# Source and timing of the layer-1 row square sums on the Activation engine, and the matching wait in the product matmuls

A Trainium2 kernel in raw Bass, reviewed for correctness before it was run.

## The reference

~~~python
import numpy as np
import jax
import jax.numpy as jnp
def _softmax(x, axis=-1):
    return jax.nn.softmax(x, axis=axis)
def _gelu(x):
    return jax.nn.gelu(x, approximate=True)
def _silu(x):
    return jax.nn.silu(x)
def _sigmoid(x):
    return jax.nn.sigmoid(x)
def _layernorm(x, axis=-1, eps=1e-05):
    m = jnp.mean(x, axis=axis, keepdims=True)
    v = jnp.var(x, axis=axis, keepdims=True)
    return (x - m) / jnp.sqrt(v + eps)
def _scatter_add(tgt, idx, src, axis=0):
    return tgt.at[idx].add(src)
def _segment_sum(src, seg, n):
    return jax.ops.segment_sum(src, seg, n)
kernel_name = 'mk_gnn_preln_d4_gnn_r16_d1814d'
def setup_inputs(seed: int=0):
    np.random.seed(seed)
    _w = jnp.asarray
    def _rec_inputs():
        import jax
        import jax.numpy as jnp
        _gk = jax.random.key(seed)
        x = -2.574e-06 + 0.06228 * jax.random.normal(jax.random.fold_in(_gk, 1), (6250, 256), jnp.float32)
        _s = jax.random.randint(jax.random.fold_in(_gk, 2), (50000,), 0, 6250, jnp.int32)
        _d = jax.random.randint(jax.random.fold_in(_gk, 3), (50000,), 0, 6250, jnp.int32)
        _loop = jnp.arange(6250, dtype=jnp.int32)
        src = jnp.concatenate([_s, _d, _loop])
        dst = jnp.concatenate([_d, _s, _loop])
        _o = jnp.argsort(dst, stable=True)
        src = src[_o]
        dst = dst[_o]
        edge_weight = jax.random.uniform(jax.random.fold_in(_gk, 13), (106250,), jnp.float32, 0.0, 0.999998)
        return (x, src, dst, edge_weight)
    x, src, dst, edge_weight = _rec_inputs()
    def _L0_gnn_setup():
        import jax, jax.numpy as jnp
        import numpy as np
        MIN_NORM = 1e-15
        BALL_EPS = 1e-05
        C = 1.0
        N_NODES, N_EDGES, D_IN, D_OUT = (2500, 20000, 256, 256)
        def _sqnorm(x):
            return jnp.sum(x * x, axis=-1, keepdims=True)
        def _norm(x):
            return jnp.maximum(jnp.sqrt(_sqnorm(x)), MIN_NORM)
        def _artanh(x):
            return jnp.arctanh(jnp.clip(x, -1.0 + 1e-07, 1.0 - 1e-07))
        def _lam(x, c):
            return jnp.maximum(2.0 / jnp.maximum(1.0 - c * _sqnorm(x), MIN_NORM), MIN_NORM)
        def mobius_add(x, y, c):
            x2, y2 = (_sqnorm(x), _sqnorm(y))
            xy = jnp.sum(x * y, axis=-1, keepdims=True)
            num = (1.0 + 2.0 * c * xy + c * y2) * x + (1.0 - c * x2) * y
            den = 1.0 + 2.0 * c * xy + c * c * x2 * y2
            return num / jnp.maximum(den, MIN_NORM)
        def expmap0(u, c):
            sc = jnp.sqrt(c)
            un = _norm(u)
            return jnp.tanh(sc * un) * u / (sc * un)
        def logmap0(p, c):
            sc = jnp.sqrt(c)
            pn = _norm(p)
            return _artanh(sc * pn) * p / (sc * pn)
        def expmap(u, base, c):
            sc = jnp.sqrt(c)
            un = _norm(u)
            second = jnp.tanh(sc * _lam(base, c) * un / 2.0) * u / (sc * un)
            return mobius_add(base, second, c)
        def logmap(p, base, c):
            sub = mobius_add(-base, p, c)
            sn = _norm(sub)
            sc = jnp.sqrt(c)
            return 2.0 / (sc * _lam(base, c)) * _artanh(sc * sn) * sub / sn
        def mobius_matvec(W, x, c):
            sc = jnp.sqrt(c)
            xn = _norm(x)
            mx = x @ W.T
            mxn = _norm(mx)
            res = jnp.tanh(mxn / xn * _artanh(sc * xn)) * mx / (mxn * sc)
            is_zero = jnp.all(mx == 0.0, axis=-1, keepdims=True)
            return jnp.where(is_zero, jnp.zeros_like(res), res)
        def project(x, c):
            n = _norm(x)
            maxn = (1.0 - BALL_EPS) / jnp.sqrt(c)
            return jnp.where(n > maxn, x / n * maxn, x)
        key = jax.random.key(seed)
        k1, k2, k3, k4, k5 = jax.random.split(key, 5)
        x_tan = 0.2 * jax.random.normal(k1, (N_NODES, D_IN), jnp.float32)
        x = project(expmap0(x_tan, C), C)
        bound = 0.05 * float(np.sqrt(6.0 / (D_IN + D_OUT)))
        weight = jax.random.uniform(k2, (D_OUT, D_IN), jnp.float32, -bound, bound)
        bias = 0.01 * jax.random.normal(k3, (D_OUT,), jnp.float32)
        edge_index = jax.random.randint(k4, (2, N_EDGES), 0, N_NODES, dtype=jnp.int32)
        edge_weight = jax.random.uniform(k5, (N_EDGES,), jnp.float32)
        return {'x': x, 'weight': weight, 'bias': bias, 'edge_index': edge_index, 'edge_weight': edge_weight}
    _L0_gnn_all = _L0_gnn_setup()
    _L0_gnn_in = {k: v for k, v in _L0_gnn_all.items() if k in ('weight', 'bias')}
    del _L0_gnn_all
    def _L1_gnn_setup():
        import jax, jax.numpy as jnp
        import numpy as np
        N_NODES = 625
        N_EDGES = 20000
        D_IN = 256
        D_OUT = 256
        MAX_NORM = 0.95
        def _expmap0(u):
            un = jnp.linalg.norm(u, axis=-1, keepdims=True)
            un_c = jnp.maximum(un, 1e-15)
            return jnp.tanh(un_c) * u / un_c
        key = jax.random.key(seed)
        ks = jax.random.split(key, 7)
        x = jax.random.normal(ks[0], (N_NODES, D_IN), dtype=jnp.float32)
        edge_index = jax.random.randint(ks[1], (2, N_EDGES), 0, N_NODES, dtype=jnp.int64)
        W = jax.random.normal(ks[2], (D_OUT, D_IN), dtype=jnp.float32) * (1.0 / np.sqrt(D_IN))
        b = jax.random.normal(ks[3], (D_OUT,), dtype=jnp.float32) * 0.02
        mag_w = jax.random.normal(ks[4], (1, D_IN), dtype=jnp.float32) * 0.02
        mag_b = jax.random.normal(ks[5], (1,), dtype=jnp.float32) * 0.02
        attn_w = jax.random.normal(ks[6], (1, 2 * D_OUT), dtype=jnp.float32) * (1.0 / np.sqrt(2 * D_OUT))
        return {'x': x, 'edge_index': edge_index, 'W': W, 'b': b, 'mag_w': mag_w, 'mag_b': mag_b, 'attn_w': attn_w}
    _L1_gnn_all = _L1_gnn_setup()
    _L1_gnn_in = {k: v for k, v in _L1_gnn_all.items() if k in ('W', 'b', 'mag_w', 'mag_b', 'attn_w')}
    del _L1_gnn_all
    def _L2_gnn_setup():
        import jax, jax.numpy as jnp
        import numpy as np
        N_NODES = 6250
        N_EDGES = 200000
        D_IN = 256
        D_OUT = 256
        ALPHA = 0.2
        key = jax.random.key(seed)
        k1, k2, k3, k4 = jax.random.split(key, 4)
        inp = jax.random.normal(k1, (N_NODES, D_IN), dtype=jnp.float32)
        edge = jax.random.randint(k2, (2, N_EDGES), 0, N_NODES, dtype=jnp.int64)
        W = jax.random.normal(k3, (D_IN, D_OUT), dtype=jnp.float32) * (1.414 * np.sqrt(2.0 / (D_IN + D_OUT)))
        a = jax.random.normal(k4, (1, 2 * D_OUT), dtype=jnp.float32) * (1.414 * np.sqrt(2.0 / (1 + 2 * D_OUT)))
        return {'input': inp, 'edge': edge, 'W': W, 'a': a}
    _L2_gnn_all = _L2_gnn_setup()
    _L2_gnn_in = {k: v for k, v in _L2_gnn_all.items() if k in ('W', 'a')}
    del _L2_gnn_all
    def _L3_gnn_setup():
        import jax, jax.numpy as jnp
        import numpy as np
        N_NODES = 6250
        N_EDGES = 100000
        D_IN = 256
        D_OUT = 256
        key = jax.random.key(seed)
        k1, k2, k3, k4, k5 = jax.random.split(key, 5)
        feat = jax.random.normal(k1, (N_NODES, D_IN), dtype=jnp.float32)
        src = jax.random.randint(k2, (N_EDGES,), 0, N_NODES, dtype=jnp.int32)
        dst = jax.random.randint(k3, (N_EDGES,), 0, N_NODES, dtype=jnp.int32)
        gain = float(np.sqrt(2.0))
        limit = gain * float(np.sqrt(6.0 / (D_IN + D_OUT)))
        w_neigh = jax.random.uniform(k4, (D_OUT, D_IN), minval=-limit, maxval=limit, dtype=jnp.float32)
        w_self = jax.random.uniform(k5, (D_OUT, D_IN), minval=-limit, maxval=limit, dtype=jnp.float32)
        b_self = jnp.zeros((D_OUT,), dtype=jnp.float32)
        return {'feat': feat, 'src': src, 'dst': dst, 'w_neigh': w_neigh, 'w_self': w_self, 'b_self': b_self}
    _L3_gnn_all = _L3_gnn_setup()
    _L3_gnn_in = {k: v for k, v in _L3_gnn_all.items() if k in ('w_neigh', 'w_self', 'b_self')}
    del _L3_gnn_all
    return {'x': x, 'src': src, 'dst': dst, 'edge_weight': edge_weight, 'L0_gnn_weight': _L0_gnn_in['weight'], 'L0_gnn_bias': _L0_gnn_in['bias'], 'L1_gnn_W': _L1_gnn_in['W'], 'L1_gnn_b': _L1_gnn_in['b'], 'L1_gnn_mag_w': _L1_gnn_in['mag_w'], 'L1_gnn_mag_b': _L1_gnn_in['mag_b'], 'L1_gnn_attn_w': _L1_gnn_in['attn_w'], 'L2_gnn_W': _L2_gnn_in['W'], 'L2_gnn_a': _L2_gnn_in['a'], 'L3_gnn_w_neigh': _L3_gnn_in['w_neigh'], 'L3_gnn_w_self': _L3_gnn_in['w_self'], 'L3_gnn_b_self': _L3_gnn_in['b_self']}
def reference(x, src, dst, edge_weight, L0_gnn_weight, L0_gnn_bias, L1_gnn_W, L1_gnn_b, L1_gnn_mag_w, L1_gnn_mag_b, L1_gnn_attn_w, L2_gnn_W, L2_gnn_a, L3_gnn_w_neigh, L3_gnn_w_self, L3_gnn_b_self):
    import jax
    import jax.numpy as jnp
    def _L0_gnn_ref(x, weight, bias, edge_index, edge_weight):
        import jax, jax.numpy as jnp
        import numpy as np
        MIN_NORM = 1e-15
        BALL_EPS = 1e-05
        C = 1.0
        N_NODES, N_EDGES, D_IN, D_OUT = (2500, 20000, 256, 256)
        def _sqnorm(x):
            return jnp.sum(x * x, axis=-1, keepdims=True)
        def _norm(x):
            return jnp.maximum(jnp.sqrt(_sqnorm(x)), MIN_NORM)
        def _artanh(x):
            return jnp.arctanh(jnp.clip(x, -1.0 + 1e-07, 1.0 - 1e-07))
        def _lam(x, c):
            return jnp.maximum(2.0 / jnp.maximum(1.0 - c * _sqnorm(x), MIN_NORM), MIN_NORM)
        def mobius_add(x, y, c):
            x2, y2 = (_sqnorm(x), _sqnorm(y))
            xy = jnp.sum(x * y, axis=-1, keepdims=True)
            num = (1.0 + 2.0 * c * xy + c * y2) * x + (1.0 - c * x2) * y
            den = 1.0 + 2.0 * c * xy + c * c * x2 * y2
            return num / jnp.maximum(den, MIN_NORM)
        def expmap0(u, c):
            sc = jnp.sqrt(c)
            un = _norm(u)
            return jnp.tanh(sc * un) * u / (sc * un)
        def logmap0(p, c):
            sc = jnp.sqrt(c)
            pn = _norm(p)
            return _artanh(sc * pn) * p / (sc * pn)
        def expmap(u, base, c):
            sc = jnp.sqrt(c)
            un = _norm(u)
            second = jnp.tanh(sc * _lam(base, c) * un / 2.0) * u / (sc * un)
            return mobius_add(base, second, c)
        def logmap(p, base, c):
            sub = mobius_add(-base, p, c)
            sn = _norm(sub)
            sc = jnp.sqrt(c)
            return 2.0 / (sc * _lam(base, c)) * _artanh(sc * sn) * sub / sn
        def mobius_matvec(W, x, c):
            sc = jnp.sqrt(c)
            xn = _norm(x)
            mx = x @ W.T
            mxn = _norm(mx)
            res = jnp.tanh(mxn / xn * _artanh(sc * xn)) * mx / (mxn * sc)
            is_zero = jnp.all(mx == 0.0, axis=-1, keepdims=True)
            return jnp.where(is_zero, jnp.zeros_like(res), res)
        def project(x, c):
            n = _norm(x)
            maxn = (1.0 - BALL_EPS) / jnp.sqrt(c)
            return jnp.where(n > maxn, x / n * maxn, x)
        c = jnp.float32(C)
        N = x.shape[0]
        src, dst = (edge_index[0], edge_index[1])
        x_src = x[src]
        x_dst = x[dst]
        msg = logmap(x_src, x_dst, c)
        msg = msg * edge_weight[:, None]
        agg = jax.ops.segment_sum(msg, dst, num_segments=N)
        u = expmap(agg, x, c)
        h = mobius_matvec(weight, u, c)
        b_ball = expmap0(jnp.broadcast_to(bias, h.shape), c)
        h = mobius_add(h, b_ball, c)
        h_tan = jax.nn.relu(logmap0(h, c))
        h = expmap0(h_tan, c)
        return project(h, c)
    def _L1_gnn_ref(x, edge_index, W, b, mag_w, mag_b, attn_w):
        import jax, jax.numpy as jnp
        import numpy as np
        N_NODES = 625
        N_EDGES = 20000
        D_IN = 256
        D_OUT = 256
        MAX_NORM = 0.95
        def _expmap0(u):
            un = jnp.linalg.norm(u, axis=-1, keepdims=True)
            un_c = jnp.maximum(un, 1e-15)
            return jnp.tanh(un_c) * u / un_c
        N = x.shape[0]
        F_out = W.shape[0]
        h_raw = x @ W.T + b
        h_dir = h_raw / jnp.maximum(jnp.linalg.norm(h_raw, axis=-1, keepdims=True), 1e-12)
        h_mag = jax.nn.sigmoid(x @ mag_w.T + mag_b) * 1.5
        h = h_dir * h_mag
        src, tgt = (edge_index[0], edge_index[1])
        h_src = h[src]
        h_tgt = h[tgt]
        a_s, a_t = (attn_w[0, :F_out], attn_w[0, F_out:])
        scores = h_src @ a_s + h_tgt @ a_t
        mx = jnp.maximum(jax.ops.segment_max(scores, tgt, num_segments=N), -1000000000.0)
        ex = jnp.exp(scores - mx[tgt])
        se = jax.ops.segment_sum(ex, tgt, num_segments=N)
        attn_weights = ex / (se[tgt] + 1e-10)
        agg = jax.ops.segment_sum(h_src * attn_weights[:, None], tgt, num_segments=N)
        h_combined = h + agg
        h_poincare = _expmap0(h_combined)
        norms = jnp.linalg.norm(h_poincare, axis=1, keepdims=True)
        return jnp.where(norms > MAX_NORM, h_poincare * (MAX_NORM / (norms + 1e-08)), h_poincare)
    def _L2_gnn_ref(input, edge, W, a):
        import jax, jax.numpy as jnp
        import numpy as np
        N_NODES = 6250
        N_EDGES = 200000
        D_IN = 256
        D_OUT = 256
        ALPHA = 0.2
        N = input.shape[0]
        F_out = W.shape[1]
        src, dst = (edge[0], edge[1])
        h = input @ W
        a1, a2 = (a[0, :F_out], a[0, F_out:])
        score_src = h @ a1
        score_dst = h @ a2
        edge_e = jnp.exp(-jax.nn.leaky_relu(score_src[src] + score_dst[dst], negative_slope=ALPHA))
        e_rowsum = jax.ops.segment_sum(edge_e, src, num_segments=N)
        h_prime = jax.ops.segment_sum(edge_e[:, None] * h[dst], src, num_segments=N)
        h_prime = h_prime / e_rowsum[:, None]
        return jax.nn.elu(h_prime)
    def _L3_gnn_ref(feat, src, dst, w_neigh, w_self, b_self):
        import jax, jax.numpy as jnp
        import numpy as np
        N_NODES = 6250
        N_EDGES = 100000
        D_IN = 256
        D_OUT = 256
        n = feat.shape[0]
        summed = jax.ops.segment_sum(feat[src], dst, num_segments=n)
        deg = jax.ops.segment_sum(jnp.ones_like(dst, dtype=feat.dtype), dst, num_segments=n)
        h_neigh_raw = summed / jnp.maximum(deg, 1.0)[:, None]
        h_neigh = h_neigh_raw @ w_neigh.T
        rst = feat @ w_self.T + b_self + h_neigh
        return rst
    edge_index = jnp.stack([src, dst])
    h = jnp.maximum(_layernorm(x, axis=-1), 0.0)
    x = x + _L0_gnn_ref(h, L0_gnn_weight, L0_gnn_bias, edge_index, edge_weight)
    h = jnp.maximum(_layernorm(x, axis=-1), 0.0)
    x = x + _L1_gnn_ref(h, edge_index, L1_gnn_W, L1_gnn_b, L1_gnn_mag_w, L1_gnn_mag_b, L1_gnn_attn_w)
    h = jnp.maximum(_layernorm(x, axis=-1), 0.0)
    x = x + _L2_gnn_ref(h, edge_index, L2_gnn_W, L2_gnn_a)
    h = jnp.maximum(_layernorm(x, axis=-1), 0.0)
    x = x + _L3_gnn_ref(h, src, dst, L3_gnn_w_neigh, L3_gnn_w_self, L3_gnn_b_self)
    return x
_drawn_inputs = setup_inputs
def setup_inputs(seed=0):
    import zlib
    import numpy as np
    out = dict(_drawn_inputs(seed))
    spreads = {'L3_gnn_b_self': (0.0, 0.1)}
    factors = {'L1_gnn_mag_w': 4.215, 'L1_gnn_attn_w': 27.442, 'L1_gnn_b': 2.707}
    for name, (base, spread) in spreads.items():
        noise = np.random.default_rng([zlib.crc32(name.encode()), seed]).standard_normal(out[name].shape)
        drawn = base * np.exp(spread * noise) if base else spread * noise
        out[name] = jnp.asarray(drawn.astype(out[name].dtype))
    for name, factor in factors.items():
        out[name] = (out[name] * factor).astype(out[name].dtype)
    return out
~~~

## The kernel before

This version failed with a data race:

~~~text
PsumBankConflict: PSUM bank conflict (core 0): Activation READ(psum) and the earlier DVE READ(psum) both use PSUM bank 5, partitions 0-31, and nothing orders them: the earlier instruction is DVE instruction #4467 and engine Activation is only synchronized with DVE instructions through #4454. Two engines may not access one 2048-byte PSUM bank within the same 32-partition quadrant at the same time, reads included and whether or not their bytes overlap (here partitions 0-127 on DVE and 0-127 on Activation): the bank is one single-ported RAM per partition and the hardware does not arbitrate. On trn2 the NEFF runs to completion and NRT reports TRAINIUM_NC_ERROR_TYPE_PSUM_COLLISION (NRT_EXEC_COMPLETED_WITH_ERR, code 1004), a colliding read can return corrupted data and a colliding Activation or DVE write is mostly dropped; measured for every pairing of a PE write, an Activation read or write and a DVE read or write in one block, clean across quadrants and across banks. Order the two with a semaphore wait, or put them on different banks. (neuron-cc's scheduler fences such pairs, in a pass concourse does not run; Tile serializes the accesses to each PSUM bank.)
Prior Instruction I-41018 : DVE TensorCopy wait:S[product]>=50 out=[dt.float32@H_set:[[12691, 128], [1, 259]]] in=[dt.float32@psum_set+2560:[[4096, 128], [1, 259]]]  update:S[product_kept]++1
[cut]
~~~

Parts that the change does not touch are left out, as marked.

~~~python
from contextlib import ExitStack
import concourse.bass as bass
from concourse import mybir
P = 128
F32 = mybir.dt.float32
BF16 = mybir.dt.bfloat16
I32 = mybir.dt.int32
ALU = mybir.AluOpType
ACT = mybir.ActivationFunctionType
AX = mybir.AxisListType
N, D, E = 6250, 256, 106250
NB = -(-N // P)
TAIL = N - (NB - 1) * P
ET = -(-E // P)
EC = -(-ET // P)
W = D + 3
AUX, AUX2, AUX3 = D, D + 1, D + 2
RING = 16
HALF = RING // 2
S_REAL = ET + NB - 1
ITERS = -(-S_REAL // RING)
S = ITERS * RING
assert S - S_REAL <= 1
SH = S // 2
UN = 7
IX_EACH = 2 * (ITERS + 1)
assert ITERS % 2 == 1
assert NB % UN == 0 and SH <= 512 and TAIL > 96
OUTER = NB // UN
ACC_BANKS = 4
SLOTS = 40
GR = 20
NG = S // GR
TURNS = S // SLOTS
BATCH = 5
HOTS = 10
CMP = 10
SUBS = GR // BATCH
OWN = 4
BIG = 2e30
LATE = 17
BY_DVE = 5
FINISH = {(4, 6): (0, 1), (5, 3): (2,), (5, 6): (3,), (6, 3): (4,), (6, 6): (5, 6)}
SQ_ACT = 37
CW = S + 4
assert S % SLOTS == 0 and SLOTS == 2 * GR
KEEP = 8
LAST = 64
assert NB <= LAST
FAR = 1 << 20
MIN_NORM, LN_EPS = 1e-15, 1e-5
CLIP = 0.99999988079071044921875
MAX_BALL = 1.0 - 1e-5
LAYERS = 4
def gnn_program(nc, x, src, dst, edge_weight, w0, bias0, w1, b1, mag_w, mag_b, attn_w, w2, a2,
                w_neigh, w_self, b_self, out):
    with ExitStack() as ctx:
        def sb(name, shape, dt=F32):
            return ctx.enter_context(nc.sbuf_tensor(name, shape, dt))
        sems = {}
        def sem(name):
            if name not in sems:
                sems[name] = ctx.enter_context(nc.semaphore(name))
            return sems[name]
        X = sb("X", [P, NB, D])
        H = sb("H", [P, NB, W])
        A = sb("A", [P, NB, W])
        G = sb("G", [P, RING, W])
# ... lines 69 to 112 left out
        table = nc.dram_tensor("table", [NB * P, W], F32, kind="Internal").ap()
        rows_dram = nc.dram_tensor("rows_dram", [S, P], BF16, kind="Internal").ap()
        cuts_dram = nc.dram_tensor("cuts_dram", [S, P + 1], BF16, kind="Internal").ap()
        links_dram = nc.dram_tensor("links_dram", [3, CW], BF16, kind="Internal").ap()
        own_dram = nc.dram_tensor("own_dram", [P, S], F32, kind="Internal").ap()
        x_dram = nc.dram_tensor("x_dram", [NB * P, D], F32, kind="Internal").ap()
        sums_dram = nc.dram_tensor("sums_dram", [NB, P, W], F32, kind="Internal").ap()
        psum = ctx.enter_context(nc.psum_tensor("psum", [P, 8, 512], F32))
        hot_bank = [psum[:, 6 + h, :].bitcast(BF16).rearrange("p (k e) -> p k e", k=HALF) for h in range(2)]
        iota_psum = psum[:, 6, P:2 * P]
        turned = [psum[:, k, 0:D] for k in range(4)]
        product = [psum[:, 4 + k, 0:W] for k in range(4)]
        late_turned, late_product = psum[:, 4, 0:D], psum[:, 5, 0:D]
        ncol = {}
# ... lines 127 to 143 left out
        RSW = NG * (P + 1)
        cuts = g_flat[0:GR, 0:RSW // 2].bitcast(BF16).rearrange("p (g e) -> p g e", g=NG)
        equal = g_flat[:, RSW // 2:RSW // 2 + GR * P // 2].bitcast(BF16).rearrange("p (k e) -> p k e", k=GR)
        assert RSW % 2 == 0 and RSW // 2 + GR * P // 2 <= RING * W
        hots = onehot[:, 0:HOTS, :]
        spare = onehot[:, HOTS:, :].rearrange("p k e -> p (k e)")
# ... lines 150 to 156 left out
        late_v = spare[:, 0:D]
        assert 2 * CW <= RING * P and CW // 2 <= 5 * P
        not_own = w_tab[:, :]
        e_flat = ecols[:, :, :].rearrange("p a b -> p (a b)")
# ... lines 161 to 188 left out
        t0_ += 3 * CW // 2
        assert t0_ <= NB * W and CW % 2 == 0
        o = 0
        rows_i, rows_f = {}, {}
# ... lines 193 to 211 left out
        row_a, row_b = h_flat[0:1, o:o + S + 1], h_flat[0:1, o + S + 1:o + 2 * S + 2]
        assert o + 2 * S + 2 <= NB * W and EC * S + S <= NB * W
        FULL = (ET - 1) // P
        WHOLE = ET - 1 - FULL * P
        REST = E - (ET - 1) * P
# ... lines 217 to 257 left out
        def _(sp):
# ... lines 259 to 374 left out
            for c in range(OUTER - 1):
                sp.wait_ge(sem("product_kept"), 4 + 3 * NB + c * UN + UN)
                sp.dma_start(out[c * UN * P:(c + 1) * UN * P, :].rearrange("(b p) d -> p b d", p=P),
                             H[:, c * UN:c * UN + UN, 0:D]).then_inc(sem("out_stored"), 16)
            c = (OUTER - 1) * UN
            sp.wait_ge(sem("product_kept"), 4 + 4 * NB)
            sp.dma_start(out[c * P:(NB - 1) * P, :].rearrange("(b p) d -> p b d", p=P), H[:, c:NB - 1, 0:D]).then_inc(sem("out_stored"), 16)
            sp.dma_start(out[(NB - 1) * P:N, :], H[0:TAIL, NB - 1, 0:D]).then_inc(sem("out_stored"), 16)
            sp.wait_ge(sem("out_stored"), 16 * (OUTER + 1))
        @block.gpsimd
        def _(pool):
            pool.iota(iota_i, [[1, S]], base=0, channel_multiplier=0).then_inc(sem("iotas"), 1)
            pool.iota(tno_i, [[P, EC]], base=0, channel_multiplier=1).then_inc(sem("iotas"), 1)
            pool.memset(ident[:, :], 0.0).then_inc(sem("ident_zero"), 1)
            pool.wait_ge(sem("ident_zero"), 1)
            pool.affine_select(out=ident[:, :], in_=ident[:, :], compare_op=ALU.not_equal, fill=1.0, base=0,
                               pattern=[[-1, P]], channel_multiplier=1).then_inc(sem("iotas"), 1)
            def gather_group(i, each, shift, slots, ix0):
                for k in range(RING):
                    if k % HALF == 0:
                        pool.wait_ge(sem("ix_ready"), i * (each // HALF) + ((shift + k) // HALF + 1))
                    pool.wait_ge(sem("slot_used"), i * each + (shift + k + 1))
                    pool.sem_inc(sem("pool_go"), 1)
                    pool.indirect_dma_start(slots[:, k, :], None, table,
                                            bass.IndirectOffsetOnAxis(ix[:, ix0 + k:ix0 + k + 1], 0)
                                            ).then_inc(sem(f"gathered{(k + ix0) // 4}"), 16)
            def gathers(q):
                pool.wait_ge(sem("x_kept"), 16 * OUTER * (q + 1))
                for s in range(S):
                    if s % BATCH == 0:
                        pool.wait_ge(sem("used"), q * S + s + BATCH)
                    pool.indirect_dma_start(ring[:, s % SLOTS, :], None, table,
                                            bass.IndirectOffsetOnAxis(src_tab[:, s:s + 1], 0)
                                            ).then_inc(sem(f"batch_in{s // BATCH % (SLOTS // BATCH)}"), 16)
            def gathers_layer0():
                with pool.Fori(0, ITERS // 2) as i:
                    for g in range(2):
                        gather_group(i, 2 * RING, g * RING, g_of[g], g * RING)
                gather_group(0, 2 * RING, S - RING, G, 0)
            pool.wait_ge(sem("table_stored"), 16)
            gathers_layer0()
            for q in range(3):
                pool.wait_ge(sem("table_stored"), 16 + 16 * OUTER * (q + 1))
                gathers(q)
        @block.tensor
        def _(pe):
            pe.sem_inc(sem("slot_used"), 2 * RING)
            pe.sem_inc(sem("used"), SLOTS)
            pe.sem_inc(sem("own_done"), 2)
            pe.wait_ge(sem("iotas"), 3)
            pe.wait_ge(sem("weights_in"), 16 * 9)
            for n in range(4):
                for co in range(2):
                    for ci in range(2):
                        ins = pe.transpose(psum[:, 4 + n, ci * D + co * P:ci * D + co * P + P],
                                           wraw[:, n, co, ci * P:ci * P + P], ident[:, :])
            ins.then_inc(sem("weights_turned"), 1)
            pe.wait_ge(sem("weights_kept"), 1)
            pe.wait_ge(sem("tiles_picked"), 1)
            for n, lhs in enumerate((rows_f["dst"], rows_f["src"], rows_f["w"], tval)):
                for h in range(2):
                    for c in range(EC):
                        ins = pe.matmul(psum[:, 2 * n + h, 0:SH], lhs[:, c, :], pick[:, c, h * SH:h * SH + SH],
                                        start=(c == 0), stop=(c == EC - 1))
            ins.then_inc(sem("tables_summed"), 1)
            pe.wait_ge(sem("tables_kept"), 1)
            for c in range(EC):
                n = min(P, S - c * P)
                ins = pe.transpose(psum[0:n, c // 4, c % 4 * P:c % 4 * P + P], dst_tab[:, c * P:c * P + n], ident[:, :])
            for h in range(2):
                ins = pe.matmul(psum[0:1, 2 + h, 0:SH], ident[:, P - 1:P], dst_tab[:, h * SH:h * SH + SH],
                                start=True, stop=True)
            ins.then_inc(sem("dst_turned"), 1)
            pe.wait_ge(sem("rows_kept"), 1)
            def turn(n, source, b):
                j = n * NB + b
                if n == 0:
                    pe.wait_ge(sem("v_ready"), 1)
                elif n < 3:
                    pe.wait_ge(sem("normed"), (n - 1) * NB + b + 1)
                else:
                    pe.wait_ge(sem("means"), b + 1)
                pe.wait_ge(sem("turned_kept"), j + 1)
                for c in range(2):
                    ins = pe.transpose(turned[j % 4][:, c * P:c * P + P], source[:, b, c * P:c * P + P], ident[:, :])
                ins.then_inc(sem("turned"), 1)
            def mult(n, weight, width, bias, b):
                j = n * NB + b
                pe.wait_ge(sem("turned_kept"), j + 5)
                pe.wait_ge(sem("product_kept"), j + 1)
                if n == 1 and b > 3:
                    pe.wait_ge(sem("squared"), b - 3)
                for c in range(2):
                    ins = pe.matmul(product[j % 4][:, 0:width], vT[:, j % UN, c * P:c * P + P], weight[:, c, :],
                                    start=(c == 0), stop=(c == 1 and bias is None))
                if bias is not None:
                    ins = pe.matmul(product[j % 4][:, 0:width], ones_row, bias, start=False, stop=True)
                ins.then_inc(sem("product"), 1)
            def transform(n, source, weight, width, bias=None):
                for b in range(NB + 1):
                    if b < NB:
                        turn(n, source, b)
                    if b:
                        mult(n, weight, width, bias, b - 1)
            def turn_late(b):
                pe.wait_ge(sem("late_kept"), b)
                for c in range(2):
                    ins = pe.transpose(late_turned[:, c * P:c * P + P], H[:, b, c * P:c * P + P], ident[:, :])
                ins.then_inc(sem("late_turned"), 1)
            def mult_late(b):
                pe.wait_ge(sem("late_kept"), b + 1)
                pe.wait_ge(sem("self_in"), b)
                for c in range(2):
                    pe.matmul(late_product, late_v[:, c * P:c * P + P], wT["wsT"][:, c, :], start=(c == 0), stop=False)
                pe.matmul(late_product, ones_row, bias_row["bs"], start=False, stop=True).then_inc(sem("late_product"), 1)
            def sum_step0(i, each, shift, slots, k):
                pe.wait_ge(sem("hot"), i * each + (shift + k + 1 + 2 * RING))
                pe.wait_ge(sem("added"), i * each + (shift + k + 1))
                landed(pe, i, shift, k)
                pe.matmul(psum[:, k % ACC_BANKS, 0:W], onehot[:, k, :], slots[:, k, :],
                          start=True, stop=True).then_inc(sem("slot_used"), 1)
            def sum_step(q, i, k):
                if q < 2:
                    pe.wait_ge(sem("hot_w"), i * SLOTS + (q * S + GR + k + 1))
                elif k % BATCH == 0:
                    pe.wait_ge(sem("hot_1"), i * (SLOTS // BATCH) + (k // BATCH + 1))
                    batch_in(pe, q, i, k // BATCH)
                pe.wait_ge(sem("sum_added"), i * SLOTS + (q * S + k + 1))
                pe.matmul(psum[:, k % ACC_BANKS, 0:W], hots[:, k % HOTS, :], ring[:, k, :],
                          start=True, stop=True).then_inc(sem("used"), 1)
            def turn_hots(i, shift, par):
                for h in range(2):
                    pe.wait_ge(sem("plain_hot"), i * 4 + (shift // HALF + h + 1))
                    pe.wait_ge(sem("hot_kept"), i * 4 + (shift // HALF + h + 1))
                    for j in range(HALF):
                        ins = pe.transpose(hot_bank[h][:, j, :], plain_of[par][:, h * HALF + j, :], ident_b[:, :])
                    ins.then_inc(sem("hot_turned"), 1)
            def own_blocks(first):
                vs = nc.values_load_multi_w_load_instructions(
                    b_tab[0:1, bass.ds(first, RING)], engines=(mybir.EngineType.PE,), min_val=0, max_val=LAST + NB - 1)[1]
                return [block_of(pe, v) for v in vs]
            def own_row(i, shift, bs, k):
                if k % HALF == 0:
                    pe.wait_ge(sem("hot_kept"), i * 4 + (shift // HALF + k // HALF + 3))
                pe.wait_ge(sem("own_used"), i * 2 * RING + (shift + k + 1))
                pe.matmul(psum[:, 4 + k % 2, 0:D + 1], oht[:, k, :], blk(H, bs[k], 0, D + 1),
                          start=True, stop=True).then_inc(sem("own_row"), 1)
            def sums_layer0():
                turn_hots(0, 0, 0)
                bs = own_blocks(0)
                for k in range(RING):
                    own_row(0, 0, bs, k)
                with pe.Fori(0, ITERS // 2) as i:
                    for g in range(2):
                        bs = own_blocks(i * 2 * RING + (g + 1) * RING)
                        turn_hots(i, (g + 1) * RING, 1 - g)
                        for k in range(RING):
                            own_row(i, (g + 1) * RING, bs, k)
                            sum_step0(i, 2 * RING, g * RING, g_of[g], k)
                for k in range(RING):
                    sum_step0(0, 2 * RING, S - RING, G, k)
            def own_batch(q, i, h, m, first):
                vs = blocks_at(mybir.EngineType.PE, i * SLOTS + first * BATCH, BATCH)
                if m == 0:
                    pe.wait_ge(sem("own_taken"), i * 2 + (first // SUBS + 1))
                pe.wait_ge(sem("hot_t"), i * (2 * SUBS) + (first + 3))
                for k in range(BATCH):
                    c = m * BATCH + k
                    ins = pe.matmul(psum[:, 4 + h, c * OWN:c * OWN + P], hot_t[:, first % 2, k, :],
                                    u_parts[:, bass.ds(vs[k] * OWN, P)], start=True, stop=True)
                ins.then_inc(sem("own_done"), 1)
            def turn_scores(n):
# ... lines 547 to 566 left out
            def softmax_sums():
# ... lines 568 to 576 left out
                def turn(i, last):
                    for h in range(2):
                        on = not (last and h)
                        n = i * 2 + (h + 2)
                        for k in range(GR):
                            sum_step(0, i, h * GR + k)
                            if on and k == 8:
                                turn_scores(n)
                            if on and k == 10:
                                turn_ends(n)
                            if on and k == 12:
                                turn_links(n)
                            if on and k == 14:
                                turn_maxima(n)
                        if on:
# ... lines 592 to 594 left out
            def scored_sums():
# ... lines 596 to 598 left out
                def turn(i, last):
                    for h in range(2):
                        for k in range(GR):
                            sum_step(1, i, h * GR + k)
                            if not (last and h) and k in (4, 8, 12, 15):
                                m = (4, 8, 12, 15).index(k)
                                own_batch(1, i, 1 - h, m, SUBS + h * SUBS + m)
                for i in range(TURNS):
                    turn(i, i == TURNS - 1)
            def plain_sums():
                pe.wait_ge(sem("table_stored"), 16 + 16 * 3 * OUTER)
                for i in range(TURNS):
                    for k in range(SLOTS):
                        sum_step(2, i, k)
                        b, at = divmod(i * SLOTS + k, LATE)
                        if b < NB and at == 2:
                            turn_late(b)
                        if b < NB and at == 8:
                            mult_late(b)
            sums_layer0()
# ... lines 619 to 626 left out
        def _(act):
# ... lines 628 to 635 left out
            def keep_turned(n, b):
                j = n * NB + b
                act.wait_ge(sem("turned"), j + 1)
                if j >= UN:
                    act.wait_ge(sem("product"), j - UN + 1)
                act.copy(vT[:, j % UN, :], turned[j % 4]).then_inc(sem("turned_kept"), 1)
            def indices(i, each, shift, half, ix0=0):
                act.wait_ge(sem("slot_used"), i * each + (shift + half * HALF + HALF))
                act.copy(ix[:, ix0 + half * HALF:ix0 + half * HALF + HALF],
                         src_tab[:, bass.ds(i * each + (shift + half * HALF), HALF)]).then_inc(sem("ix_ready"), 1)
            def weigh0(i, each, shift, k, par=0):
                act.wait_ge(sem("slot_used"), i * each + (shift + k + 1 + RING))
                func(onehot[:, k, :], plain_of[par][:, k, :], ACT.Identity,
                     scale=coef[:, k:k + 1]).then_inc(sem("hot"), 1)
            def group_coefs(q, i, h):
                act.wait_ge(sem("z_ready"), i * 2 + (q * NG + h + 1))
                func(cg[h % 2], zg[h % 2], ACT.Exp).then_inc(sem("coef_ready"), 1)
                if q == 0:
                    func(fade, fall, ACT.Exp, bias=zero_col[0:1, 0:1]).then_inc(sem("fade"), 1)
                act.wait_ge(sem("coef_ready"), i * 2 + (q * NG + h + 3))
            def weigh(q, i, t):
                if t % CMP == 0:
                    act.wait_ge(sem("equal_in"), i * (SLOTS // CMP) + (q * (S // CMP) + t // CMP + 1))
                act.wait_ge(sem("used"), i * SLOTS + (SLOTS + q * S + t + 1 - HOTS))
                func(hots[:, t % HOTS, :], equal[:, t % GR, :], ACT.Identity,
                     scale=cg[t // GR][:, t % GR:t % GR + 1]).then_inc(sem("hot_w"), 1)
            def dst_rows_in(i, first):
                act.wait_ge(sem("hot_t"), i * (2 * SUBS) + (first + 1))
                act.sem_inc(sem("act_go"), 1)
                m = first % 2
                act.dma_start(dst_rows[:, m, :, :],
                              rows_dram[bass.ds(i * SLOTS + first * BATCH, BATCH), :].rearrange("(o k) e -> o k e", o=1)
                              .to_broadcast([P, BATCH, P])).then_inc(sem(f"dst_rows{m}"), 16)
            def weighted(q):
                if q == 1:
                    act.wait_ge(sem("table_stored"), 16 + 16 * 2 * OUTER)
                    for first in range(SUBS):
                        dst_rows_in(0, first)
                group_coefs(q, 0, 0)
                def turn(i, last):
                    for h in range(2):
                        for k in range(GR):
                            if q == 1 and k in (0, 3, 7, 11) and not (last and h):
                                dst_rows_in(i, SUBS + h * SUBS + (0, 3, 7, 11).index(k))
                            weigh(q, i, h * GR + k)
                        if not (last and h):
                            group_coefs(q, i, h + 1)
                for i in range(TURNS):
                    turn(i, i == TURNS - 1)
            def rstd(n):
                act.wait_ge(sem("var_ready"), n + 1)
                func(col("std"), mv[:, :, 1], ACT.Sqrt, bias=tiny[:, 0:1]).then_inc(sem("std_ready"), 1)
            def relu_norm(n):
                act.wait_ge(sem("rstd_ready"), n + 1)
                with act.Fori(0, OUTER) as i:
                    for k in range(UN):
                        b = i * UN + k
                        ins = func(blk(H, b), blk(X, b), ACT.Relu, bias=colb("nmr", b), scale=colb("rstd", b))
                    ins.then_inc(sem("h_ready"), 1)
                chain.eng.wait_ge(sem("h_ready"), OUTER * (n + 1))
            def square_sums(source, name, go, n, done):
                act.wait_ge(sem(go), n)
                with act.Fori(0, OUTER) as i:
                    for k in range(UN):
                        b = i * UN + k
                        if k == 0:
                            act.wait_ge(sem("sq_turn"), sq[0] * OUTER + i + 1)
                        ins = func(vT[:, k, :], blk(source, b), ACT.Square, accum_out=colb(name, b))
                    ins.then_inc(sem("sq_turn"), 1)
                sq[0] += 1
                act.wait_ge(sem("sq_turn"), sq[0] * OUTER + 1)
                act.sem_inc(sem(done), 1)
            def root_part(n, c):
                act.wait_ge(sem("var_part"), (n - 1) * OUTER + c + 1)
                func(part_of(col("std"), c), mv[:, c * UN:c * UN + UN, 1], ACT.Sqrt, bias=tiny[:, 0:1]).then_inc(sem("std_part"), 1)
            def norm_block(n, b):
                if b % UN == 0:
                    act.wait_ge(sem("rstd_part"), (n - 1) * OUTER + b // UN + 1)
                func(H[:, b, 0:D], X[:, b, :], ACT.Relu, bias=col("nmr")[:, b:b + 1],
                     scale=col("rstd")[:, b:b + 1]).then_inc(sem("normed"), 1)
            def square_block(source, name, b, k):
                func(square_out[:, k % 2, :], source, ACT.Square, accum_out=col(name)[:, b:b + 1]).then_inc(sem("squared"), 1)
            def norm_and_turn(n, squares=False):
                root_part(n, 0)
                for b in range(NB + 2):
                    if b < NB:
                        norm_block(n, b)
                    if 0 < b <= NB:
                        keep_turned(n, b - 1)
                    if squares and b > 1:
                        act.wait_ge(sem("product"), n * NB + b - 1)
                        square_block(product[(n * NB + b - 2) % 4][:, 0:D], "mm", b - 2, b)
                    if b < NB and b % UN == 3 and b // UN + 1 < OUTER:
                        root_part(n, b // UN + 1)
            sq = [0]
            act.sem_inc(sem("sq_turn"), 1)
            rstd(0)
            relu_norm(0)
            square_sums(H, "x2", "h_ready", OUTER, "x2_ready")
            def keep_hots(i, shift):
                for h in range(2):
                    act.wait_ge(sem("hot_turned"), i * 4 + (shift // HALF + h + 1))
                    act.wait_ge(sem("own_row"), i * 2 * RING + (shift + h * HALF + HALF))
                    act.copy(oht[:, h * HALF:h * HALF + HALF, :], hot_bank[h]).then_inc(sem("hot_kept"), 1)
            def edge_roots(n):
                act.wait_ge(sem("sn2"), n)
                func(ec[10], ec[9], ACT.Sqrt).then_inc(sem("sn"), 1)
            def edge_logs(n):
                act.wait_ge(sem("sn_clipped"), n)
                func(ec[14], ec[13], ACT.Ln, bias=tiny[:, 1:2])
                func(ec[15], ec[13], ACT.Ln, bias=tiny[:, 1:2], scale=-1.0).then_inc(sem("logs"), 1)
            def group_layer0(i, g, last=False):
                n = i * 2 + (g + 1)
                edge_roots(n)
                edge_logs(n)
                if not last:
                    keep_hots(i, (g + 1) * RING)
                act.wait_ge(sem("coefs"), n)
                for k in range(RING):
                    weigh0(i, 2 * RING, g * RING, k, g % 2)
                if not last:
                    for half in range(2):
                        indices(i, 2 * RING, (g + 2) * RING, half, g * RING)
            ec = [ecols[:, n, :] for n in range(18)]
            act.sem_inc(sem("own_row"), RING)
            for g in range(2):
                for half in range(2):
                    indices(0, 2 * RING, g * RING, half, g * RING)
            keep_hots(0, 0)
            with act.Fori(0, ITERS // 2) as i:
                for g in range(2):
                    group_layer0(i, g)
            group_layer0(0, ITERS - 1, True)
            def node_func(n, out_, in_, f, **kw):
                act.wait_ge(sem("arg_ready"), n)
                func(out_, in_, f, **kw).then_inc(sem("value_ready"), 1)
            def node_logs(n, c):
                act.wait_ge(sem("arg_ready"), n)
                func(col("ln_p"), col(c), ACT.Ln, bias=tiny[:, 1:2])
                func(col("ln_m"), col(c), ACT.Ln, bias=tiny[:, 1:2], scale=-1.0).then_inc(sem("value_ready"), 1)
            square_sums(A, "aa", "sq_go", 1, "sq_done")
            node_func(1, col("f0"), col("f0"), ACT.Sqrt)
            node_func(2, col("f0"), col("f0"), ACT.Tanh)
            square_sums(A, "vv", "sq_go", 2, "sq_done")
            for b in range(NB):
                keep_turned(0, b)
            square_sums(A, "mm", "sq_go", 3, "sq_done")
            node_func(3, tiny[:, 3:4], tiny[:, 2:3], ACT.Sqrt)
            node_func(4, tiny[:, 4:5], tiny[:, 3:4], ACT.Tanh)
            node_func(5, col("f0"), col("f0"), ACT.Sqrt)
            node_logs(6, "f1")
            node_func(7, col("f2"), col("f2"), ACT.Sqrt)
            node_func(8, col("f3"), col("f3"), ACT.Tanh)
            square_sums(A, "aa", "sq_go", 4, "sq_done")
            node_func(9, col("f0"), col("f0"), ACT.Sqrt)
            node_logs(10, "f1")
            act.wait_ge(sem("log_ready"), 1)
            with act.Fori(0, OUTER) as i:
                for k in range(UN):
                    b = i * UN + k
                    ins = func(blk(A, b), blk(A, b), ACT.Relu, scale=colb("f2", b))
                ins.then_inc(sem("tan_ready"), 1)
            square_sums(A, "xa", "tan_ready", OUTER, "sq_done")
            node_func(11, col("f0"), col("f0"), ACT.Sqrt)
            node_func(12, col("f1"), col("f0"), ACT.Tanh)
            norm_and_turn(1, squares=True)
            act.wait_ge(sem("arg_ready"), 13)
            func(col("f0"), col("f0"), ACT.Sqrt)
            func(col("mag"), H[:, :, AUX], ACT.Sigmoid, bias=mag_b_col[:, 0:1]).then_inc(sem("value_ready"), 1)
            act.wait_ge(sem("scale_ready"), 1)
            for c in range(BY_DVE, OUTER):
                for b in part(c):
# ... lines 808 to 810 left out
            for b in range(SQ_ACT):
                act.wait_ge(sem("combined"), b + 1)
                square_block(A[:, b, 0:D], "aa", b, b)
            act.wait_ge(sem("arg_ready"), 14)
            chain(func(col("f0"), col("f0"), ACT.Sqrt))
# ... lines 816 to 838 left out
        def _(dve):
# ... lines 840 to 852 left out
            dve.sem_inc(sem("small_consts"), 1)
            dve.sem_inc(sem("product_kept"), 4)
            dve.sem_inc(sem("added"), ACC_BANKS)
            dve.sem_inc(sem("hot"), 2 * RING)
# ... lines 857 to 1113 left out
            def keep_product(n, b, out_):
                dve.wait_ge(sem("product"), n * NB + b + 1)
                return dve.tensor_copy(out_, product[(n * NB + b) % 4][:, 0:out_.shape[1]]).then_inc(sem("product_kept"), 1)
            for b in range(NB):
                keep_product(0, b, A[:, b, 0:D])
            dve.wait_ge(sem("product_kept"), 4 + NB)
            ask_squares()
            dots(A, lambda b: wide["bb"], "mb")
# ... lines 1122 to 1137 left out
            chain(tt(col("t3"), col("t3"), col("t4"), ALU.mult))
            scalar_func(ts(col("f2"), col("mm"), MIN_NORM ** 2, None, ALU.max))
            scalar_func(tt(col("f3"), col("f2"), col("t3"), ALU.mult))
            chain(dve.reciprocal(col("t4"), col("f2")))
            chain(tt(col("rho"), col("f3"), col("t4"), ALU.mult))
            chain(tt(col("t1"), col("rho"), col("rho"), ALU.mult))
            chain(tt(col("hl"), col("t1"), col("mm"), ALU.mult))
            chain(tt(col("xy"), col("rho"), col("mb"), ALU.mult))
            chain(ts(col("y2"), col("xy"), 0.0, tiny[:, 6:7], ALU.mult, ALU.add))
# ... lines 1147 to 1188 left out
            def norm_pipe(n, update, evac, part_done):
                for c in range(-2, OUTER):
                    for k in range(UN):
                        if c >= 0:
                            evac(c * UN + k)
                        if c + 2 < OUTER:
                            update((c + 2) * UN + k)
                            if k:
                                block_stats(n, (c + 2) * UN + k - 1)
                        if k == 3 and 0 <= c + 1 < OUTER:
                            finish_part(n, c + 1)
                    if c + 2 < OUTER:
                        block_stats(n, (c + 2) * UN + UN - 1)
                        var_part(n, c + 2)
                    if c >= 0 and part_done is not None:
                        part_done(c)
            def add_to_x(b):
# ... lines 1206 to 1246 left out
            def softmax_sums():
# ... lines 1248 to 1256 left out
                def turn(i, last):
                    for h in range(2):
                        at = blocks_at(mybir.EngineType.DVE, i * SLOTS + h * GR, GR)
                        fade_first(i, h)
                        for k in range(GR):
                            add_sum(0, i, h * GR + k, at[k], same_g[:, h:h + 1] if k == 0 else None)
                            if last and h:
                                continue
                            if k == 3:
# ... lines 1266 to 1305 left out
            def scored_sums():
# ... lines 1307 to 1312 left out
                def turn(i, last):
                    for h in range(2):
                        at = blocks_at(mybir.EngineType.DVE, i * SLOTS + h * GR, GR)
                        for k in range(GR):
                            add_sum(1, i, h * GR + k, at[k])
                            if last and h:
                                continue
                            if k in (0, 4, 8, 12):
# ... lines 1321 to 1329 left out
            def plain_sums():
# ... lines 1331 to 1336 left out
                def turn(i, last):
                    for t in range(SLOTS):
                        if t % GR == 0:
                            at = blocks_at(mybir.EngineType.DVE, i * SLOTS + t, GR)
                        if t % BATCH == 0 and not (last and t == SLOTS - BATCH):
                            ones(i, t // BATCH + 1)
                        add_sum(2, i, t, at[t % GR])
                        b, late = divmod(i * SLOTS + t, LATE)
                        if b < NB and late == 14:
                            dve.wait_ge(sem("late_product"), b + 1)
                            dve.wait_ge(sem(f"x_again{b // UN % 2}"), 16 * (b // UN // 2 + 1))
# ... lines 1348 to 1351 left out
            norm_pipe(1, add_to_x, lambda b: keep_product(1, b, H[:, b, :]), None)
            dve.wait_ge(sem("product_kept"), 4 + 2 * NB)
            dve.wait_ge(sem("squared"), NB)
            scalar_func(ts(col("f0"), col("mm"), 1e-24, None, ALU.max))
            chain(dve.reciprocal(col("t1"), col("f0")))
            chain(stt(col("t1"), col("mag"), 1.5, col("t1"), ALU.mult, ALU.mult))
# ... lines 1358 to 1385 left out
            for c in range(2):
                for j, name in enumerate(("a_src", "a_dst")):
                    chain(stt(junk[:, 2 * c + j, :], wT["w2T"][:, c, 0:D], 1.0, wide[name], ALU.mult, ALU.mult,
                              accum_out=wT["w2T"][:, c, D + j:D + j + 1]))
            dve.wait_ge(sem("squared"), NB + SQ_ACT)
            scalar_func(ts(col("f0"), col("aa"), MIN_NORM ** 2, None, ALU.max))
            chain(dve.reciprocal(col("t1"), col("f0")))
# ... lines 1393 to 1404 left out
            def scores_in(c):
                dve.wait_ge(sem("product_kept"), 4 + 2 * NB + c * UN + UN)
                chain(dve.tensor_copy(part_of(col("u"), c), H[:, c * UN:c * UN + UN, AUX]))
                dve.memset(H[:, c * UN:c * UN + UN, AUX], 1.0).then_inc(sem("scores_in"), 1)
# ... lines 1409 to 1448 left out
            for j in range(NB + 4):
                if j < NB:
                    rows(A, "t0", j).then_inc(sem("means"), 1)
                if j >= 4:
                    b = j - 4
                    dve.wait_ge(sem("product"), 3 * NB + b + 1)
                    tt(H[:, b, 0:D], H[:, b, 0:D], product[(3 * NB + b) % 4][:, 0:D], ALU.add).then_inc(sem("product_kept"), 1)
_INS = ["x", "src", "dst", "edge_weight", "L0_gnn_weight", "L0_gnn_bias", "L1_gnn_W", "L1_gnn_b", "L1_gnn_mag_w",
        "L1_gnn_mag_b", "L1_gnn_attn_w", "L2_gnn_W", "L2_gnn_a", "L3_gnn_w_neigh", "L3_gnn_w_self", "L3_gnn_b_self"]
def kernel(**inputs):
# ... lines 1459 to 1463 left out
    for name in _INS:
        a = _np.ascontiguousarray(inputs[name])
        arrays[f"in_{name}"] = a
        args.append(nc.dram_tensor(f"in_{name}", a.shape, mybir.dt.from_np(a.dtype), kind="ExternalInput").ap())
    args.append(nc.dram_tensor("out_0", (N, D), F32, kind="ExternalOutput").ap())
# ... lines 1469 to 1471 left out
~~~

## The change

The layer-1 transform needs the squared norm of every product row. The Activation engine now takes it from the copy that the Vector engine has already placed in `H`, not from the PSUM product bank, so only the Vector engine reads banks 4 to 7. The square runs one step later in the software pipeline, behind `product_kept`. With Activation no longer reading PSUM products, the tensor engine drops its wait on `squared` before it reuses a product bank.

~~~diff
--- before.py
+++ after.py
@@ -461,10 +461,8 @@
             def mult(n, weight, width, bias, b):
                 j = n * NB + b
                 pe.wait_ge(sem("turned_kept"), j + 5)
                 pe.wait_ge(sem("product_kept"), j + 1)
-                if n == 1 and b > 3:
-                    pe.wait_ge(sem("squared"), b - 3)
                 for c in range(2):
                     ins = pe.matmul(product[j % 4][:, 0:width], vT[:, j % UN, c * P:c * P + P], weight[:, c, :],
                                     start=(c == 0), stop=(c == 1 and bias is None))
                 if bias is not None:
@@ -716,16 +714,16 @@
             def square_block(source, name, b, k):
                 func(square_out[:, k % 2, :], source, ACT.Square, accum_out=col(name)[:, b:b + 1]).then_inc(sem("squared"), 1)
             def norm_and_turn(n, squares=False):
                 root_part(n, 0)
-                for b in range(NB + 2):
+                for b in range(NB + 3):
                     if b < NB:
                         norm_block(n, b)
                     if 0 < b <= NB:
                         keep_turned(n, b - 1)
-                    if squares and b > 1:
-                        act.wait_ge(sem("product"), n * NB + b - 1)
-                        square_block(product[(n * NB + b - 2) % 4][:, 0:D], "mm", b - 2, b)
+                    if squares and b > 2:
+                        act.wait_ge(sem("product_kept"), n * NB + b + 2)
+                        square_block(H[:, b - 3, 0:D], "mm", b - 3, b)
                     if b < NB and b % UN == 3 and b // UN + 1 < OUTER:
                         root_part(n, b // UN + 1)
             sq = [0]
             act.sem_inc(sem("sq_turn"), 1)
~~~

## The check

The check is the build for the chip, then a run in the instruction-level simulator with its race detector on. The run must end, and the outputs must be finite and agree with the reference within bounds. The ways it can end:

A. it passes
B. a data race: two accesses to the same memory (SBUF, PSUM or DRAM) that nothing orders, a PSUM bank conflict among them
C. a semaphore race: a wait that different increments can meet, or an increment or clear that is not ordered with a wait and can change what the wait sees
D. deadlock or hang: instructions wait on each other for ever, whether the build finds the cycle, the simulator stops, or the run times out
E. NaN or inf turns up in an output or on the way
F. wrong values: finite, but they differ from the reference by more than the check allows
G. a read of memory that was never written or still holds another tile's data, or an access out of bounds
H. the build refuses the kernel: no space, an operand or instruction that the hardware rules do not allow, or a check of the builder such as low-precision accumulation
I. the chip stops the program with an error

## The review, before the run

**PSUM banks.** `product[k]` is banks 4 to 7. PE writes them, and in this phase only DVE reads them, through `keep_product`. PE reuses a bank behind `pe.wait_ge(sem("product_kept"), j + 1)`. The counter starts at 4, so this means block j-4 has been copied out. Activation reads only `turned[j % 4]`, banks 0 to 3, which DVE does not touch here. The reported ACT/DVE conflict on bank 5 is gone, and dropping the PE wait on `squared` is sound for PSUM.

**Read of `H`.** After `keep_product(1, b', …)` the counter is 4 + 49 + b' + 1. Step b reads block b-3, which needs 49 + b + 2. The code waits for `n * NB + b + 2`, which matches. At b = 3 it is 54 and at b = 51 it is 102 = 4 + 2·49. Only DVE increments are seen on this counter, so they arrive in order. The next writers of `H` and the reader of `mm` come after `dve.wait_ge(sem("squared"), NB)`. The loop of NB + 3 steps gives exactly 49 squares.

**Deadlock.**
- ACT step b needs the copy of block b-3. That needs `mult(b-3)`, which needs `keep_turned(b-3)` from step b-2.
- DVE stops at k = 3 of chunk c for `finish_part(c+1)`. Its root is issued at ACT step 7c+3, after the square of block 7c, which DVE copied at k = 0 of that chunk.
- `norm_block(7(c+1))` needs that finish, which sits behind the copy of block 7c+3. Its inputs exist by ACT step 7c+4.
- `var_part(c+1)` is signalled at the end of DVE chunk c-1, so the root's wait is met. No cycle was found.

**Scratch `square_out`.** This deserves the least trust. `square_out[:, k % 2, :]` has two halves, and k is the loop index b. Step b overwrites what step b-2 wrote, on the same engine, with no wait of its own. Elsewhere the kernel orders such rewrites: `square_sums` waits on `sq_turn` before it rewrites `vT[:, 0, :]`.

Before the change, step b waited for `product` of block b-2. `mult(b-2)` had waited for `keep_turned(b-2)`, issued in step b-1, after the square of step b-2. Every reuse was therefore covered, the last step included.

Now step b waits for block b-3. That leads back to `keep_turned(b-3)`, issued in step b-2 just before that step's square. The wait proves nothing about that square.

Up to b = 49 another path covers it. `keep_turned(b-1)` waits on `turned`, PE had waited on `normed` ≥ b, and `norm_block(b-1)` comes after the square of step b-2.

Steps 50 and 51 have no `norm_block` or `keep_turned`:
- Step 50 writes half 0, last written in step 48. Its wait, `product_kept` ≥ 101, proves ACT only through `keep_turned(47)`, the instruction just before that square.
- Step 51 writes half 1, last written in step 49. Its wait proves ACT only through `keep_turned(48)`, again one instruction short.
- The removed `squared` wait on PE gives no help now either.

If the detector demands an order for writes by one engine, this is a write-write race. The bytes are scratch, so values would not suffer. The later `SQ_ACT` loop uses the same two halves behind `combined` only. It shows no self-order in the visible lines, and the failing run never reached it. That loop either relies on a hidden wait, is a second race, or shows that such pairs are tolerated.

**Other points.** Shapes agree: `H[:, b - 3, 0:D]` is [128, 256] fp32, as is the scratch half. `accum_out` columns are distinct per block. Numerics are unchanged, since `H` holds an fp32 copy of the product. Code behind the earlier failure point went unchecked in that run.

A 35%, B 54%, C 2%, D 3%, E 1%, F 3%, G 1%, H 1%, I 0%

Forecast: B

## The result

The version failed with a data race.

~~~text
RaceCondition: Single-core race (core 0)
WRITE(plain) without proper synchronization with prior op WRITE(plain) which is Activation instruction #1873, but this WRITE is only synchronized with Activation instructions through #1872.
Prior Instruction I-33015 : ACT Activation wait:S[product_kept]>=99 out=[dt.float32@plain_set:[[1024, 128], [1, 256]], dt.float32@cols_set+388:[[1764, 128], [1, 1]]] in=[dt.float32@H_set+11655:[[12691, 128], [1, 256]], dt.float32@zero_col_set:[[1, 128], [1, 1]], 1, 0] func=ActivationFunctionType.Square  update:S[squared]++1
Current Instruction I-33022 : ACT Activation wait:S[product_kept]>=101 out=[dt.float32@plain_set:[[1024, 128], [1, 256]], dt.float32@cols_set+390:[[1764, 128], [1, 1]]] in=[dt.float32@H_set+12173:[[12691, 128], [1, 256]], dt.float32@zero_col_set:[[1, 128], [1, 1]], 1, 0] func=ActivationFunctionType.Square  update:S[squared]++1
~~~

## The repair

A later version passed the same check. Against the failing version:

~~~diff
--- before.py
+++ after.py
@@ -705,30 +705,32 @@
                 act.sem_inc(sem(done), 1)
             def root_part(n, c):
                 act.wait_ge(sem("var_part"), (n - 1) * OUTER + c + 1)
                 func(part_of(col("std"), c), mv[:, c * UN:c * UN + UN, 1], ACT.Sqrt, bias=tiny[:, 0:1]).then_inc(sem("std_part"), 1)
             def norm_block(n, b):
                 if b % UN == 0:
                     act.wait_ge(sem("rstd_part"), (n - 1) * OUTER + b // UN + 1)
                 func(H[:, b, 0:D], X[:, b, :], ACT.Relu, bias=col("nmr")[:, b:b + 1],
                      scale=col("rstd")[:, b:b + 1]).then_inc(sem("normed"), 1)
-            def square_block(source, name, b, k):
-                func(square_out[:, k % 2, :], source, ACT.Square, accum_out=col(name)[:, b:b + 1]).then_inc(sem("squared"), 1)
+            def square_block(source, name, b, m):
+                if m >= 2:
+                    act.wait_ge(sem("squared"), m - 1)
+                func(square_out[:, m % 2, :], source, ACT.Square, accum_out=col(name)[:, b:b + 1]).then_inc(sem("squared"), 1)
             def norm_and_turn(n, squares=False):
                 root_part(n, 0)
                 for b in range(NB + 3):
                     if b < NB:
                         norm_block(n, b)
                     if 0 < b <= NB:
                         keep_turned(n, b - 1)
                     if squares and b > 2:
                         act.wait_ge(sem("product_kept"), n * NB + b + 2)
-                        square_block(H[:, b - 3, 0:D], "mm", b - 3, b)
+                        square_block(H[:, b - 3, 0:D], "mm", b - 3, b - 3)
                     if b < NB and b % UN == 3 and b // UN + 1 < OUTER:
                         root_part(n, b // UN + 1)
             sq = [0]
             act.sem_inc(sem("sq_turn"), 1)
             rstd(0)
             relu_norm(0)
             square_sums(H, "x2", "h_ready", OUTER, "x2_ready")
             def keep_hots(i, shift):
                 for h in range(2):
@@ -802,19 +804,19 @@
             func(col("mag"), H[:, :, AUX], ACT.Sigmoid, bias=mag_b_col[:, 0:1]).then_inc(sem("value_ready"), 1)
             act.wait_ge(sem("scale_ready"), 1)
             for c in range(BY_DVE, OUTER):
                 for b in part(c):
                     ins = func(H[:, b, 0:D], H[:, b, 0:D], ACT.Identity, scale=col("t1")[:, b:b + 1])
                 ins.then_inc(sem("rows_scaled_act"), 1)
             weighted(0)
             for b in range(SQ_ACT):
                 act.wait_ge(sem("combined"), b + 1)
-                square_block(A[:, b, 0:D], "aa", b, b)
+                square_block(A[:, b, 0:D], "aa", b, NB + b)
             act.wait_ge(sem("arg_ready"), 14)
             chain(func(col("f0"), col("f0"), ACT.Sqrt))
             func(col("f1"), col("f0"), ACT.Tanh).then_inc(sem("value_ready"), 1)
             norm_and_turn(2)
             weighted(1)
             act.wait_ge(sem("weights_2"), 1)
             for b in range(NB + 1):
                 if b < NB:
                     func(H[:, b, 0:D], A[:, b, 0:D], ACT.Relu, scale=col("t1")[:, b:b + 1]).then_inc(sem("elu_in"), 1)
~~~

## Which parts matter

Each of these was run through the same check:

- only the part of the repair at lines 714 to 715 (from `def square_block(source, name, b, k):`) of the failing version: deadlocked ("DeadlockException: Deadlock detected! / simulate(): machine quiescent with 21 timeline(s) still parked — deadlock: /   core 0 I-1112: parked on SemWait { wait: SyncWait { sync_type: semaphore, id: 109, ant_name: Some("table_stored"), wait_mode: sem_ge_imm, wait_value: Some(128), wait_reg: None }, receive_overhead_ns: 8 }")
- only the part of the repair at lines 725 to 725 (from `square_block(H[:, b - 3, 0:D], "mm", b - 3, b)`) of the failing version: failed with a data race, as before
- only the part of the repair at lines 811 to 811 (from `square_block(A[:, b, 0:D], "aa", b, b)`) of the failing version: failed with a data race, as before
- the repair without its part at lines 714 to 715 (from `def square_block(source, name, b, k):`) of the failing version: failed with a data race, as before
- the repair without its part at lines 725 to 725 (from `square_block(H[:, b - 3, 0:D], "mm", b - 3, b)`) of the failing version: deadlocked ("DeadlockException: Deadlock detected! / simulate(): machine quiescent with 21 timeline(s) still parked — deadlock: /   core 0 I-1112: parked on SemWait { wait: SyncWait { sync_type: semaphore, id: 109, ant_name: Some("table_stored"), wait_mode: sem_ge_imm, wait_value: Some(128), wait_reg: None }, receive_overhead_ns: 8 }")
- the repair without its part at lines 811 to 811 (from `square_block(A[:, b, 0:D], "aa", b, b)`) of the failing version: failed with a data race, as before

## Why

**The fault.** Activation rewrites a scratch half of `square_out` with nothing that proves its own earlier write there is finished. The lines are `act.wait_ge(sem("product_kept"), n * NB + b + 2)` and `square_block(H[:, b - 3, 0:D], "mm", b - 3, b)`. The write itself is `func(square_out[:, k % 2, :], source, ACT.Square, ...)`, where k is b, so step b rewrites the half of step b-2. The message calls the buffer `plain`; the declaration of `square_out` is left out.

**Matching the message.** One row of `H` is 259 elements.
- The prior instruction reads at `H_set+11655` = 45 · 259, so it is block 45 and step 48. Its wait is 49 + 48 + 2 = 99, as printed.
- The current one reads at `H_set+12173` = 47 · 259, so it is block 47 and step 50. Its wait is 101, as printed.
- Both steps are even, and both write offset 0 of `plain`.

**Why the wait falls short.** `product_kept` ≥ 101 shows that block 47 was copied, so `mult` of block 47 ran. That `mult` had waited on `pe.wait_ge(sem("turned_kept"), j + 5)`, which shows that `keep_turned` of block 47 is done. Activation issues that copy in step 48, just before the square of step 48. The proof ends one instruction early, hence "#1873" against "#1872".

Up to step 49 a second chain helps: `keep_turned` waits on `turned`, and PE had waited on `normed`. Steps 50 and 51 run neither `norm_block` nor `keep_turned`. Before the change the wait on `product` of block b-2 led to `keep_turned` of step b-1, after the square of step b-2.

**The repair.** The cure is `if m >= 2:` with `act.wait_ge(sem("squared"), m - 1)`. Square number m is increment m+1, so the wait shows that square m-2, the last writer of that half, has completed. This is a real order. It needs m to count squares without a gap, which the two call-site edits supply: `b - 3` in the first loop and `NB + b` in the second.

The runs show that all three parts are needed:
- **Without the wait** (lines 725 alone, 811 alone, or the repair without 714 to 715) the data race stays. The new numbers alone order nothing.
- **The wait without line 725** deadlocks. In Activation's code the wait stands before the `func` that carries `.then_inc(sem("squared"), 1)`. At b = 3 the first call passes m = 3 and waits for 2. The count is 0, and the only visible increments come from `square_block` itself, so Activation waits for squares that stand after its wait. The printed wait on `table_stored` for 128 is taken to be a consequence: 16 + 16 · 7 is the value in the Pool code for q = 0, but the engine is not printed.
- **Without line 811** there is still a race. In the `SQ_ACT` loop m = b, at most 36, asks for at most 35 when `squared` already stands at 49. The wait is always met and proves nothing there.

The removed wait, `pe.wait_ge(sem("squared"), b - 3)`, does not matter to this fault. Had it been kept, that wait at `mult` of block 47 would itself prove only 44 squares, and 46 are needed (not run).

**Not settled.** The messages of the partial runs that raced are not printed. That the run without line 811 fails in the `SQ_ACT` loop is inferred from the arithmetic.

## On a chip

Probably only the checker objects: both writes come from Activation, whose queue the Trainium skill's page "PSUM — Partial Sum Buffer" calls strict FIFO; no visible line reads `square_out` in this phase, and the wanted sums go to distinct `accum_out` columns. This rests on that page and the visible code. Nothing shown measures two overlapping ScalarE writes to SBUF, and other uses of `plain` may stand in lines left out.

## The review in hindsight

The review chose B and named the very pair that the tool reported: "Step 50 writes half 0, last written in step 48." The deciding step was to follow the new wait back to the Activation instruction it proves: "That leads back to `keep_turned(b-3)`, issued in step b-2 just before that step's square." It then asked which other chain covers each step, and found that the one through `normed` ends when `norm_block` and `keep_turned` run out. This predicted steps 50 and 51 as the first uncovered ones, and the tool's "#1873" against "#1872" is that one missing instruction.

It also compared with the old wait, which had covered every reuse, and noted that the removed `squared` wait on PE gives no help now.

On the `SQ_ACT` loop it left three readings open. The run without line 811 points to the second, another race. The lines that increment `combined` are left out, so it could not be closed by reading. No real flaw stands out.

## What to carry to other kernels

When a wait is moved to another semaphore or by one pipeline step, list every reuse it had been ordering by accident, scratch outputs of the same engine included, and follow the new wait back to the exact instruction it proves. Check the draining steps of a software pipeline separately, because the instructions that supplied the order may no longer run there. When an engine waits on its own counter before reusing a slot, number the uses without a gap across all loops: a number that is too high can ask for an increment that comes only after the wait, which deadlocks, and one that is too low can be met before the use it should prove has finished.
